# Four-layer graph network: relational convolutions, graph attention, residual layer norms

A Trainium2 kernel in raw Bass, and a series of changes to it. Each change is traced through the code, then its result is given.

The kernel runs a list of phases on five engines; after each phase every engine drains, adds one to `bar` and waits for all five. In a relational layer, PE multiplies node features by split weights to fill a table in DRAM, and a walk phase then sums the messages of `KP` steps. In the walk, Pool gathers each step's rows into the 32-slot `walk_ring`, ACT writes norm-scaled high halves, DVE writes the remaining low halves and the 0/1 `marks`, and PE multiplies both halves into one of eight PSUM banks. DVE adds each bank into the accumulator window named by `win`. Counting semaphores such as `got`, `high_ready`, `low_ready`, `step_done` and `added` order the engines within the walk.

## The inputs

The reference program's inputs, by name, type and shape:

~~~text
x: float32 [6250, 256]
src: int32 [100000]
dst: int32 [100000]
edge_attr_3: float32 [100000, 3]
edge_type_16: int32 [100000]
edge_type_20: int32 [100000]
edge_type_32: int32 [100000]
edge_weight1: float32 [100000, 1]
L0_gnn_bases: float32 [8, 256, 256]
L0_gnn_w_comp: float32 [32, 8]
L1_gnn_weight: float32 [16, 256, 256]
L1_gnn_gate_weight: float32 [16, 256, 1]
L2_gnn_W: float32 [256, 256]
L2_gnn_a_src: float32 [8, 32]
L2_gnn_a_dst: float32 [8, 32]
L2_gnn_edge_W: float32 [256, 3]
L2_gnn_edge_b: float32 [256]
L2_gnn_bias: float32 [256]
L3_gnn_weight: float32 [20, 256, 256]
~~~

## The kernel

This version passes the check below. Parts that the changes do not touch are left out, as marked.

~~~python
from contextlib import ExitStack
import concourse.bass as bass
from concourse import mybir
F32 = mybir.dt.float32
F32R = mybir.dt.float32r
I32 = mybir.dt.int32
U8 = mybir.dt.uint8
BF16 = mybir.dt.bfloat16
ALU = mybir.AluOpType
ACT = mybir.ActivationFunctionType
AX = mybir.AxisListType
P = 128
D = 256
HEADS, HD = 8, 32
HROW = HEADS * (HD + 1)
GROW = HEADS + D
W2C = D + 2 * HEADS
BASES = 8
R0, R1, R3 = 32, 16, 20
BIG = 1.0e30
EPS = 1e-5
G = 8
U = 2 * G
RH = 4
RU = RH * G
FIELDS = 9
DST, SRC, T32, T16, T20, NORM, ATTR = range(7)
def build(nc, x, edges, dst_last, bases, w_compT, w1, gate1T, w2, w2T, a_src, a_dst, edge_wT,
          edge_b, bias2, w3, ident_one, out, stop=None):
    N = out.shape[0]
    NWIN = x.shape[0] // P
    NW1 = -(-N // P)
    TILES = edges.shape[0]
    STEPS = TILES + NW1 - 1
    KP = -(-STEPS // RU) * RU
    KC = -(-KP // P)
    ITERS = KP // U
    RITERS = KP // RU
    QS = P // HEADS
    QM = KP // QS
    NSC = KP * HEADS
    BLK = 4
    assert NWIN % 2 == 0 and KP + G <= KC * P and KP % QS == 0 and QM % BLK == 0 and KP < 256 * 4
    table = nc.dram_tensor("table", (NWIN * P, R0 * D), F32).ap()
    w0_dram = nc.dram_tensor("w0_dram", (R0, D, D), F32).ap()
    attr_dram = nc.dram_tensor("attr_dram", (KC * P, 9, P), BF16).ap()
    place_dram = nc.dram_tensor("place_dram", (KP // G + 1, G * P), BF16).ap()
    rows_dram = nc.dram_tensor("rows_dram", (KP // G, P, G * GROW), F32).ap()
    gat_table = nc.dram_tensor("gat_table", (NWIN * P, GROW), F32).ap()
    with ExitStack() as ctx:
        def sb(name, shape, dt=F32):
            return ctx.enter_context(nc.sbuf_tensor(name, shape, dt))
        def sb_both(name, shape):
            with nc.sbuf_tensor(name, shape, F32) as plain:
                pass
            return plain, sb(name + "_r", shape, F32R)
        def sem(name):
            return ctx.enter_context(nc.semaphore(name))
        X = sb("X", [P, NWIN, D])
        A = sb("A", [P, 2 * NSC + 16])
# ... lines 61 to 79 left out
        S = sb("S", [P, G, HEADS])
# ... lines 81 to 83 left out
        ps = ctx.enter_context(nc.psum_tensor("ps", [P, 8, 512], F32))
        acc = A[:, 0:NWIN * GROW].rearrange("p (w c) -> p w c", c=GROW)
        UNIT = 3 * 512
        WHALF = 12 * 2 * D
# ... lines 88 to 95 left out
        place = work[:, 1024:2048].bitcast(BF16).rearrange("p (h c) -> p h c", h=2)
        def w_rel(rels, low):
            return W_r[:, low * WHALF:low * WHALF + 2 * rels * D].rearrange("p (c n) -> p c n", c=2)
        alpha = A[:, 0:NSC].rearrange("p (k h) -> p k h", h=HEADS)
        hbuf = W[:, 0:NWIN * HROW].rearrange("p (w c) -> p w c", c=HROW)
        w2ext = work[:, 1024:1024 + 2 * W2C].rearrange("p (c o) -> p c o", c=2)
        gate_w = work[:, 1536:1536 + 2 * R1].rearrange("p (c r) -> p c r", c=2)
        gat_stage = A[:, 0:2 * W2C].rearrange("p (u c) -> p u c", u=2)
        w2nat = onehot[:, 0:4, :].rearrange("p (c a) b -> p c (a b)", c=2)
        gat_rows = gat_table.rearrange("(w p) c -> w p c", p=P)
        def row_halves(more):
            m = more.rearrange("p (s c) -> p s c", c=GROW)
            return [ring[:, 0:G, :], ring[:, G:U, :], m[:, 0:G, :], m[:, G:U, :]]
        score_rows = row_halves(A[:, 2 * NSC - U * GROW:2 * NSC])
        sum_rows = row_halves(W[:, 0:U * GROW])
        walk_ring = W[:, 0:RU * D].rearrange("p (s c) -> p s c", c=D)
        halves = W_r[:, RU * D:RU * D + G * 2 * D].rearrange("p (s t c) -> p s t c", t=2, c=D)
        marks = W_r[:, RU * D + G * 2 * D:RU * D + G * 2 * D + G * P].rearrange("p (s e) -> p s e", e=P)
        LEAD = 2
        assert RU * D + G * 2 * D + G * P <= 2 * NSC
        assert NSC + 1280 + 4 * HROW <= 2 * NSC - U * GROW and U * GROW <= NSC
        alphaT = W[:, 0:NSC]
        keyT = W[:, NSC:2 * NSC]
        maxT = W[:, NSC:2 * NSC]
        penalty = A[:, 0:NSC + 1]
        prefix = A[:, NSC + 8:2 * NSC + 8]
        ex = W[:, NSC:2 * NSC].rearrange("p (k h) -> p k h", h=HEADS)
        span = KC * P
        dl_i = A[0:NW1, 0:TILES].bitcast(I32)
        dl_f = A[0:NW1, 800:800 + TILES]
        k_i = A[0:NW1, 1600:1600 + span].bitcast(I32)
        k_f = A[0:NW1, 2500:2500 + span]
# ... lines 128 to 145 left out
        IB = D // 4
        HB = IB // 2
# ... lines 148 to 151 left out
        def rowv(n, m):
            return work[0:1, n * P:(n + m) * P]
# ... lines 154 to 173 left out
            def __init__(self, weights, rels, r0, total, gated, spare, ahead):
                self.weights, self.rels, self.r0, self.total, self.gated, self.ahead = weights, rels, r0, total, gated, ahead
                self.banks = rels * D // 512
                self.makes_gates = gated and not spare
                self.norms = {R1: 0, R3: 2}.get(total) if not spare else None
                self.unit_banks = [range(0, -(-self.banks // 2)), range(-(-self.banks // 2), self.banks)]
                assert not gated or 4 * UNIT + 2 * rels * D <= 2 * NSC - NWIN * R1
                assert len(self.unit_banks[0]) * 512 <= UNIT and 2 * rels * D <= WHALF and self.banks <= (4 if gated else 6)
                self.raw = (A[:, 4 * UNIT:4 * UNIT + 2 * rels * D].rearrange("p (c n) -> p c n", c=2)
                            if spare else W[:, WHALF:WHALF + 2 * rels * D].rearrange("p (c n) -> p c n", c=2))
                self.table = table.rearrange("n c -> (n c)")[0:NWIN * P * total * D]
        class Walk:
            def __init__(self, name, rounds, rels, tcol, table_):
                self.rounds, self.rels, self.tcol, self.table = rounds, rels, tcol, table_
                self.ix_ready, self.onehot_ready, self.high_ready, self.low_ready, self.step_done, self.added = (
                    sem(f"{name}_{n}") for n in ("ix_ready", "onehot_ready", "high_ready", "low_ready", "step_done", "added"))
            def arrived(self, i):
                return i * 16 + (16 + 16 * self.rounds)
        def passes(weights, total, cuts, gated):
            made, r0 = [], total
            for n in reversed(range(len(cuts))):
                r0 -= cuts[n]
                made.insert(0, Pass(weights, cuts[n], r0, total, gated, n > 0, made[0] if made else None))
            assert r0 == 0
            return made
        p0 = passes(w0_dram, R0, (12, 10, 10), False)
        p1 = passes(w1, R1, (8, 8), True)
        p3 = passes(w3, R3, (10, 10), False)
# ... lines 202 to 210 left out
        walk1 = Walk("s1", RITERS, R1, 1, p1[0].table)
        walk3 = Walk("s3", 3 * RITERS, R3, 2, p3[0].table)
        gw = Walk("sg", 2 * RITERS, 1, 0, None)
        g_copied, g_turned, g_xt, g_out, g_row, g_hbuf = (sem("g_" + n) for n in (
            "copied", "turned", "xt", "out", "row", "hbuf"))
        g_stored = [sem(f"g_stored{u}") for u in range(2)]
        (a_targets, a_ones, a_encps, a_relu, a_hd, a_prod, a_red, a_alpha) = (
            sem("a_" + n) for n in ("targets", "ones", "encps", "relu", "hd", "prod", "red", "alpha"))
        a_attr = [sem(f"a_attr{h}") for h in range(2)]
        a_spill = [sem(f"a_spill{h}") for h in range(RH)]
        m_copied, m_turned, m_evac, m_exp, m_back, m_out, m_cols, m_row = (sem("m_" + n) for n in (
            "copied", "turned", "evac", "exp", "back", "out", "cols", "row"))
        b_row = [sem(f"b_row{h}") for h in range(RH)]
        b_exp, b_mult, b_onehot, b_done, b_added = (sem("b_" + n) for n in (
            "exp", "mult", "onehot", "done", "added"))
        def relational(ps_list, walk_):
            return [(part, p) for p in ps_list for part in ("split", "pass")] + [("walk", walk_)]
        PHASES = ([("setup", None), ("weights", p0[0])] + relational(p0, walk0) + [("norm", 0)] + relational(p1, walk1) +
                  [("norm", 1), ("heads", None), ("gat_rows", None), ("scores", None), ("softmax", None),
                   ("gather_sum", None), ("norm", 2)] + relational(p3, walk3) + [("norm", 3)])
        if stop is not None:
            PHASES = PHASES[:stop]
        def run(eng, parts):
            for n, (name, what) in enumerate(PHASES):
                if name in parts:
                    parts[name](what)
                eng.drain().then_inc(bar, 1)
                eng.wait_ge(bar, 5 * (n + 1))
        block = ctx.enter_context(nc.Block())
        @block.sync
        def _(sp):
            seen = [0]
            def load(dst, src):
                sp.dma_start(dst, src).then_inc(loaded, 16)
                seen[0] += 16
            def setup(_):
                load(dl_i, dst_last.partition_broadcast(NW1))
                sp.wait_ge(u_wsel, 1)
# ... lines 249 to 274 left out
            def load_raw(ps_):
                for c in range(2):
                    load(ps_.raw[:, c, :].rearrange("p (r o) -> p r o", o=D),
                         ps_.weights[ps_.r0:ps_.r0 + ps_.rels, c * P:(c + 1) * P, :].rearrange("r p o -> p r o"))
                if ps_.gated and ps_.r0 == 0:
                    load(gate_w[:, :, :], gate1T.rearrange("(c p) r -> p c r", p=P))
            def weights(ps_):
                load_raw(ps_)
                sp.wait_ge(loaded, seen[0])
# ... lines 284 to 321 left out
            def store_gat_rows(_):
                with sp.Fori(0, NWIN // 2) as i:
                    for u in range(2):
                        sp.wait_ge(g_row, i * 2 + (u + 3))
                        sp.dma_start(gat_rows[bass.ds(i * 2 + u, 1)].squeeze(0), gat_stage[:, u, 0:GROW]).then_inc(g_stored[u], 16)
                for u in range(2):
                    sp.wait_ge(g_stored[u], 16 * (NWIN // 2) + 16)
            def spill(_):
                sp.wait_ge(a_ones, 1)
                def attributes(i, h):
                    for j in range(3):
                        sp.dma_start(attrT[32 * j:32 * j + 9, h % 2, :].rearrange("c (k e) -> c k e", e=P),
                                     attr_dram[bass.ds(i * RU + h * G, G)].rearrange("k c e -> c k e")).then_inc(a_attr[h % 2], 16)
                    sp.dma_start(place[:, h % 2, :], place_dram[bass.ds(i * RH + h, 1)].squeeze(0).partition_broadcast(P)).then_inc(a_attr[h % 2], 16)
                attributes(0, 0)
                with sp.Fori(0, RITERS) as i:
                    for h in range(RH):
                        sp.wait_ge(a_hd, i * (2 * G) + ((h + 1) * G // 2 + G // 2))
                        attributes(i, h + 1)
                        for j in range(G):
                            sp.wait_ge(got[h * G + j], gw.arrived(i))
                        sp.dma_start(rows_dram[bass.ds(i * RH + h, 1)].squeeze(0).rearrange("p (s c) -> p s c", c=GROW),
                                     score_rows[h]).then_inc(a_spill[h], 16)
                for h in range(RH):
                    sp.wait_ge(a_spill[h], 16 * RITERS + 16)
            def load_bias(_):
                load(ring[:, 0, 0:D], bias2.partition_broadcast(P))
                sp.wait_ge(loaded, seen[0])
                sp.sem_inc(z_done, 1)
            def reload(_):
                with sp.Fori(0, RITERS) as i:
                    for h in range(RH):
                        sp.wait_ge(b_done, i * RU + (h * G + G))
                        sp.dma_start(sum_rows[h], rows_dram[bass.ds(i * RH + h, 1)].squeeze(0).rearrange("p (s c) -> p s c", c=GROW)
                                     ).then_inc(b_row[h], 16)
# ... lines 357 to 363 left out
        def _(pool):
            def setup(_):
                pool.iota(w128_i, [[0, 1]], base=0, channel_multiplier=P).then_inc(u_iota, 1)
                pool.iota(k_i, [[1, span]], base=0, channel_multiplier=0).then_inc(u_iota, 1)
                pool.iota(step_i, [[P, KC]], base=0, channel_multiplier=1).then_inc(u_iota, 1)
                pool.iota(iota[:, :], [[1, P]], base=0, channel_multiplier=0,
                          allow_small_or_imprecise_dtypes=True).then_inc(u_iota, 1)
                pool.iota(col[:, 7:8], [[0, 1]], base=0, channel_multiplier=1,
                          allow_small_or_imprecise_dtypes=True).then_inc(u_iota, 1)
                pool.memset(ident[:, :], 0.0).then_inc(u_ident, 1)
                pool.wait_ge(u_ident, 1)
                pool.affine_select(out=ident[:, :], in_=ident[:, :], compare_op=ALU.not_equal, fill=1.0,
                                   base=0, pattern=[[-1, P]], channel_multiplier=1).then_inc(u_ident, 1)
                pool.wait_ge(u_tile, 1)
                for c in range(KC):
                    pool.indirect_dma_start(out=rec[:, c, :, :].rearrange("p f e -> p (f e)").bitcast(I32), out_offset=None,
                                            in_=edges.rearrange("t f e -> t (f e)"),
                                            in_offset=bass.IndirectOffsetOnAxis(ap=tile_i[:, c:c + 1], axis=0)).then_inc(u_rec, 16)
                pool.wait_ge(u_rec, 16 * KC)
            def gather(src, places, wk, spilled=None):
                halves = len(places)
                with pool.Fori(0, KP // (halves * G)) as i:
                    for h, place_ in enumerate(places):
                        pool.wait_ge(wk.ix_ready, i * halves + (h + 1))
                        if spilled is not None:
                            pool.wait_ge(spilled[h], i * 16 + 16)
                        pool.sem_inc(claimed, 1)
                        for j in range(G):
                            pool.indirect_dma_start(out=place_[:, j, :], out_offset=None, in_=src,
                                                    in_offset=bass.IndirectOffsetOnAxis(ap=ix[:, h, j:j + 1], axis=0)
                                                    ).then_inc(got[h * G + j], 16)
            def walk(wk):
                src = wk.table.rearrange("(a o) -> a o", o=D)
                pool.wait_ge(wk.ix_ready, 1)
                for s in range(KP):
                    if s >= RU:
                        pool.wait_ge(wk.step_done, s - RU + 1)
                    pool.indirect_dma_start(out=walk_ring[:, s % RU, :], out_offset=None, in_=src,
                                            in_offset=bass.IndirectOffsetOnAxis(ap=idx[:, s:s + 1], axis=0)).then_inc(got[s % RU], 16)
            def scores(_):
                gather(gat_table, score_rows, gw, a_spill)
            def weigh(_):
                with pool.Fori(0, RITERS) as i:
                    for h, half in enumerate(sum_rows):
                        rows = half[:, :, HEADS:GROW].rearrange("p k (h d) -> p k h d", d=HD)
                        pool.wait_ge(b_exp, i * RH + (h + 1))
                        pool.tensor_tensor(rows, rows, half[:, :, 0:HEADS].unsqueeze(3).to_broadcast([P, G, HEADS, HD]),
                                           ALU.mult).then_inc(b_mult, 1)
            def add_bias(_):
                pool.wait_ge(z_done, 1)
                pool.tensor_tensor(X[:, :, :], X[:, :, :], ring[:, 0:1, 0:D].to_broadcast([P, NWIN, D]), ALU.add).then_inc(z_biased, 1)
            run(pool, {"setup": setup, "walk": walk, "scores": scores, "softmax": add_bias, "gather_sum": weigh})
        @block.vector
        def _(dve):
            done = [0]
            def ch(ins):
                ins.then_inc(dve_done, 1)
                done[0] += 1
                dve.wait_ge(dve_done, done[0])
            def setup(_):
                ch(dve.memset(wsel, 0.0))
                dve.sem_inc(u_wsel, 1)
# ... lines 426 to 461 left out
                for c in range(KC):
                    dve.tensor_scalar(rows32[:, c], recf[:, c, DST, :], tile_f[:, c:c + 1], -1.0, ALU.subtract, ALU.max).then_inc(u_rows, 1)
                dve.wait_ge(u_rows, KC)
                ch(dve.tensor_scalar(rows16, rows32, float(P), None, ALU.min))
# ... lines 466 to 469 left out
                ch(dve.memset(idx[:, KP:KP + RU], 0.0))
            def split(ps_):
                for b in range(ps_.banks):
                    bank = slice(b * 512, (b + 1) * 512)
                    low = w_rel(ps_.rels, 1)[:, :, bank]
                    dve.wait_ge(q_w_high, b + (1 + ps_.before["w_high"]))
                    dve.tensor_tensor(low, ps_.raw[:, :, bank], w_rel(ps_.rels, 0)[:, :, bank].bitcast(F32), ALU.subtract).then_inc(q_w_low, 1)
            def copies(ps_):
                def to_place(window, u):
                    if ps_.norms is not None:
                        normalise(window, xs[:, u, :], q_copied)
                        normalise(window)
                    else:
                        dve.tensor_copy(xs[:, u, :], X[:, bass.ds(window, 1), :].squeeze(1)).then_inc(q_copied, 1)
                def body(i, more):
                    for u in range(2):
                        turned = ps[:, 6 + u, 0:D].rearrange("p (c n) -> p c n", c=2)
                        dve.wait_ge(q_turned, i * 2 + (u + 1 + ps_.before["turned"]))
                        dve.tensor_copy(xt_high[:, u, :, :], turned).then_inc(q_xt_high, 1)
                        if more:
                            to_place(i * 2 + (u + 2), u)
                        dve.wait_ge(q_xt_high, i * 2 + (u + 1 + ps_.before["xt_high"]))
                        dve.tensor_tensor(xt_low[:, u, :, :], turned, xt_high[:, u, :, :].bitcast(F32), ALU.subtract).then_inc(q_xt_ready, 1)
                for u in range(2):
                    to_place(u, u)
# ... lines 495 to 497 left out
            def window_registers(i, h):
                _, regs = nc.values_load_multi_w_load_instructions(
                    win[0:1, bass.ds(i * U + h * G, G)], engines=[dve.engine], min_val=0, max_val=NWIN - 1,
                    skip_runtime_bounds_check_because="a step's window counts windows that have begun, at most all of them")
                return regs
            def steps(width, weighed, onehot_ready, step_done, added, granted):
                def build(s, j):
                    dve.tensor_scalar(onehot[:, j, :], iota[:, :], dloc[:, s], norm[:, s] if weighed else None, ALU.is_equal,
                                      ALU.mult if weighed else ALU.bypass).then_inc(onehot_ready, 1)
                for j in range(G):
                    build(slice(j, j + 1), j)
                with dve.Fori(0, ITERS) as i:
                    for h in range(2):
                        regs = window_registers(i, h)
                        for j in range(G):
                            dve.wait_ge(step_done, i * U + (h * G + j + 1 + granted))
                            build(bass.ds(i * U + (h * G + j + G), 1), j)
                            dve.wait_ge(added, i * U + (h * G + j + G))
                            a = acc[:, bass.ds(regs[j], 1), 0:width].squeeze(1)
                            dve.tensor_tensor(a, a, ps[:, j, 0:width], ALU.add).then_inc(added, 1)
                dve.wait_ge(added, KP + G)
                dve.wait_ge(onehot_ready, KP + G)
            def walk(wk):
                ch(dve.scalar_tensor_tensor(idx[:, 0:KP], srcf[:, :], float(wk.rels), types[:, wk.tcol, :], ALU.mult, ALU.add))
                dve.sem_inc(wk.ix_ready, 1)
                ch(dve.memset(A[:, 0:NWIN * GROW], 0.0))
                def mark(k):
                    return dve.tensor_scalar(marks[:, k % G, :], iota[:, :], dloc[:, k:k + 1], None, ALU.is_equal).then_inc(wk.onehot_ready, 1)
                def low(k):
                    dve.wait_ge(wk.high_ready, k + 1)
                    dve.scalar_tensor_tensor(halves[:, k % G, 1, :], walk_ring[:, k % RU, :], norm[:, k:k + 1],
                                             halves[:, k % G, 0, :].bitcast(F32), ALU.mult, ALU.subtract).then_inc(wk.low_ready, 1)
                for k in range(G):
                    mark(k)
                for k in range(LEAD):
                    low(k)
                def window_of(k):
                    _, (reg,) = nc.values_load_multi_w_load_instructions(
                        win[0:1, k:k + 1], engines=[dve.engine], min_val=0, max_val=NWIN - 1,
                        skip_runtime_bounds_check_because="a step's window counts windows that have begun, at most all of them")
                    return reg
                window = window_of(0)
                for s in range(KP):
                    if s + LEAD < KP:
                        low(s + LEAD)
                    if s + 1 < KP:
                        window_next = window_of(s + 1)
                    dve.wait_ge(wk.step_done, s + 1)
                    if s + G < KP:
                        mark(s + G)
                    if s:
                        dve.wait_ge(wk.added, s)
                    a = acc[:, bass.ds(window, 1), 0:D].squeeze(1)
                    dve.tensor_tensor(a, a, ps[:, s % G, 0:D], ALU.add).then_inc(wk.added, 1)
                    window = window_next
                dve.wait_ge(wk.added, KP)
            def normalise(window, to=None, done_=ln_normed):
                row = X[:, bass.ds(window, 1), :].squeeze(1)
                dve.tensor_scalar(row if to is None else to, row, stat[:, 0, bass.ds(window, 1)],
                                  stat[:, 2, bass.ds(window, 1)], ALU.subtract, ALU.mult).then_inc(done_, 1)
            def residual_norm(layer):
                mean, var, rstd = stat[:, 0, :], stat[:, 1, :], stat[:, 2, :]
                if layer == 1:
                    ch(dve.memset(small[:, :], 0.0))
                    ch(dve.memset(enc_w[:, :], 0.0))
                    dve.sem_inc(z_zero, 1)
                if layer == 2:
# ... lines 565 to 572 left out
                with dve.Fori(0, NWIN // 2) as i:
                    for u in range(2):
                        dve.bn_stats(row_stats[:, bass.ds(i * 2 + u, 1), :].squeeze(1),
                                     X[:, bass.ds(i * 2 + u, 1), :].squeeze(1)).then_inc(ln_stats, 1)
                dve.wait_ge(ln_stats, NWIN * (layer + 1))
                mean_e, dev_e, mean_o, dev_o = (row_stats[:, :, n] for n in (1, 2, 4, 5))
# ... lines 579 to 593 left out
            def heads(_):
                part, rest = A[0:96, 0:HROW // 2].bitcast(BF16), A[0:96, 512:512 + HROW]
                ch(dve.tensor_copy(part, enc_w[:, :]))
                ch(dve.tensor_copy(enc_b[0:32, :], part[0:32]))
                ch(dve.tensor_tensor(rest, enc_w[:, :], part, ALU.subtract))
                ch(dve.tensor_copy(part, rest))
                ch(dve.tensor_copy(enc_b[32:64, :], part[32:64]))
                ch(dve.tensor_tensor(rest, rest, part, ALU.subtract))
                ch(dve.tensor_copy(enc_b[64:96, :], rest[64:96]))
                for c in range(2):
                    dve.wait_ge(z_ps, c + 1)
                    ch(dve.tensor_copy(w2ext[:, c, 0:HEADS], ps[:, c, 0:HEADS]))
                    ch(dve.tensor_copy(w2ext[:, c, HEADS + D:W2C], ps[:, c, HEADS:2 * HEADS]))
            def gat_rows_(_):
                dve.sem_inc(g_hbuf, 2)
                with dve.Fori(0, NWIN // 2) as i:
                    for u in range(2):
                        dve.tensor_copy(xs[:, u, :], X[:, bass.ds(i * 2 + u, 1), :].squeeze(1)).then_inc(g_copied, 1)
                    for u in range(2):
                        dve.wait_ge(g_turned, i * 2 + (u + 1))
# ... lines 614 to 619 left out
            def scores(_):
                ch(dve.tensor_copy(idx[:, 0:KP], srcf[:, :]))
                for h in range(RH):
                    dve.tensor_copy(ix[:, h, :], idx[:, h * G:(h + 1) * G]).then_inc(gw.ix_ready, 1)
                ch(dve.memset(attrT[:, :, :], 0.0))
                for j in range(3):
# ... lines 626 to 631 left out
                def target_matrices(i, h):
                    dve.wait_ge(a_attr[h % 2], i * (64 * RH // 2) + (h // 2 * 64 + 64))
                    dve.tensor_scalar(targets[h % 2], place[:, h % 2, :], col[:, 7:8], None, ALU.is_equal).then_inc(a_targets, 1)
                target_matrices(0, 0)
                with dve.Fori(0, RITERS) as i:
                    for h in range(RH):
                        def reduce_pair(n, q):
                            dve.wait_ge(a_prod, n + 3)
                            if q == 0:
                                dve.wait_ge(a_alpha, i * RH + (h + 1))
                            dve.tensor_reduce(S[:, 2 * q:2 * q + 2, :], prod[:, q % 2].rearrange("p e (h d) -> p e h d", d=HD + 1),
                                              AX.X, ALU.add).then_inc(a_red, 1)
                        for q in range(4):
# ... lines 645 to 648 left out
                            dve.tensor_tensor(prod[:, q % 2], enc[:, q % 2], ps[:, 4 + 2 * (q % 2):6 + 2 * (q % 2), 0:HROW],
                                              ALU.mult).then_inc(a_prod, 1)
                            if q == 1:
                                target_matrices(i, h + 1)
# ... lines 653 to 656 left out
                        for j in range(G):
                            dve.wait_ge(got[h * G + j], gw.arrived(i))
                        dve.tensor_tensor(alpha[:, bass.ds(i * RU + h * G, G), :], S[:, :, :],
                                          score_rows[h][:, :, 0:HEADS], ALU.add).then_inc(a_alpha, 1)
                        dve.wait_ge(a_alpha, i * RH + (h + 2))
                        dve.tensor_copy(ix[:, h, :], idx[:, bass.ds(i * RU + (h * G + RU), G)]).then_inc(gw.ix_ready, 1)
                dve.wait_ge(gw.ix_ready, RH * RITERS + RH)
            def softmax(_):
                ch(dve.scalar_tensor_tensor(A[:, 0:NSC], A[:, 0:NSC], 0.2, A[:, 0:NSC], ALU.mult, ALU.max))
# ... lines 666 to 740 left out
            def gather_sum(_):
                dve.sem_inc(b_added, G)
                steps(GROW, False, b_onehot, b_done, b_added, RU)
# ... lines 744 to 746 left out
        def _(act):
            def setup(_):
                for m in range(32):
                    n = m // 4
                    act.wait_ge(u_wps, m + 1)
                    if m % 4 == 0 and n >= 2:
                        act.wait_ge(u_wst[n % 2], 64 * (n // 2))
                    act.activation(wout[:, n % 2, (m % 4) * 512:(m % 4 + 1) * 512], ps[:, 6 + m % 2, :], ACT.Copy).then_inc(u_wevac, 1)
            def split(ps_):
                for b in range(ps_.banks):
                    bank = slice(b * 512, (b + 1) * 512)
                    act.activation(w_rel(ps_.rels, 0)[:, :, bank], ps_.raw[:, :, bank], ACT.Copy).then_inc(q_w_high, 1)
            def evacuate(ps_):
                act.sem_inc(q_bank_free, ps_.banks)
                if ps_.gated:
# ... lines 762 to 764 left out
                with act.Fori(0, NWIN // 2) as i:
                    for u in range(2):
                        if ps_.gated:
# ... lines 768 to 771 left out
                            else:
                                act.activation(gate[:, u, :], of_window, ACT.Copy).then_inc(q_gate_ready, 1)
                            act.wait_ge(q_gate_ready, i * 2 + (u + 3 + ps_.before["gate_ready"]))
                        for v in range(2):
# ... lines 776 to 779 left out
                                act.wait_ge(q_bank_full, i * (2 * ps_.banks) + (u * ps_.banks + b + 1 + ps_.before["bank_full"]))
                                if ps_.gated:
                                    r = ps_.r0 + 2 * b
                                    act.activation(dst[:, 0:D], ps[:, b, 0:D], ACT.Copy, scale=gate[:, u, r:r + 1])
                                    ins = act.activation(dst[:, D:512], ps[:, b, D:512], ACT.Copy, scale=gate[:, u, r + 1:r + 2])
                                else:
                                    ins = act.activation(dst, ps[:, b, :], ACT.Copy)
                                ins.then_inc(q_bank_free, 1)
                            act.wait_ge(q_bank_free, i * (2 * ps_.banks) + ((u + 1) * ps_.banks + ps_.unit_banks[v][-1] + 1 + ps_.before["bank_free"]))
                            act.sem_inc(q_unit_full, 1)
                        if ps_.makes_gates:
                            act.activation(of_window, gate[:, u, :], ACT.Copy).then_inc(q_gates_kept, 1)
            def high_halves(wk):
                for s in range(KP):
                    if s >= G:
                        act.wait_ge(wk.step_done, s - G + 1)
                    act.wait_ge(got[s % RU], wk.arrived(s // RU))
                    act.activation(halves[:, s % G, 0, :], walk_ring[:, s % RU, :], ACT.Copy, scale=norm[:, s:s + 1]).then_inc(wk.high_ready, 1)
            def std(layer):
                act.wait_ge(ln_var, layer + 1)
                act.activation(stat[:, 2, :], stat[:, 1, :], ACT.Sqrt).then_inc(ln_std, 1)
            def gat_rows_(_):
                act.sem_inc(g_row, 2)
                for u in range(2):
                    act.sem_inc(g_stored[u], 16)
                with act.Fori(0, NWIN // 2) as i:
                    for u in range(2):
                        act.wait_ge(g_out, i * 2 + (u + 1))
                        act.wait_ge(g_stored[u], i * 16 + 16)
                        act.wait_ge(g_hbuf, i * 2 + (u + 1))
                        act.activation(gat_stage[:, u, :], ps[:, u, 0:W2C], ACT.Copy).then_inc(g_row, 1)
            def scores(_):
                act.sem_inc(a_relu, 2)
                for h in range(RH):
                    act.sem_inc(a_spill[h], 16)
                with act.Fori(0, ITERS) as i:
                    for q in range(G):
                        n, e = i * G + q, q % 2
                        act.wait_ge(a_encps, n + 1)
                        act.wait_ge(a_prod, n + 1)
                        act.activation(enc[:, e], ps[:, 2 * e:2 * e + 2, 0:HROW], ACT.Relu).then_inc(a_relu, 1)
            def softmax(_):
                act.sem_inc(m_evac, 2)
                with act.Fori(0, QM // BLK) as i:
                    act.wait_ge(m_turned, i + 2)
                    act.activation(W[:, bass.ds(i * 512, 512)], ps[:, 0, :], ACT.Copy).then_inc(m_evac, 1)
                    act.activation(W[:, bass.ds(i * 512 + NSC, 512)], ps[:, 1, :], ACT.Copy).then_inc(m_evac, 1)
                with act.Fori(0, QM // BLK) as i:
                    act.wait_ge(m_back, i + 1)
                    act.activation(work[:, 0:512], W[:, bass.ds(i * 512, 512)], ACT.Exp).then_inc(m_exp, 1)
            def exps(_):
                with act.Fori(0, RITERS) as i:
                    for h in range(RH):
                        act.wait_ge(b_row[h], i * 16 + 16)
                        act.activation(sum_rows[h][:, :, 0:HEADS], ex[:, bass.ds(i * RU + h * G, G), :], ACT.Copy).then_inc(b_exp, 1)
            run(act, {"setup": setup, "split": split, "pass": evacuate, "walk": high_halves, "norm": std, "gat_rows": gat_rows_,
                      "scores": scores, "softmax": softmax, "gather_sum": exps})
        @block.tensor
        def _(pe):
            def setup(_):
                pe.wait_ge(u_below, 1)
                for c in range(2):
                    pe.matmul(ps[:, c, 0:span // 2], ones_rows, below[:, c * (span // 2):(c + 1) * (span // 2)], start=True, stop=True)
                for c in range(KC):
                    ins = pe.matmul(ps[:, 2, c:c + 1], below[:, c * P:(c + 1) * P], ones_col, start=True, stop=True)
                ins.then_inc(u_win, 1)
                pe.wait_ge(u_wrow, 64)
                for m in range(32):
                    if m % 16 == 0:
                        pe.wait_ge(u_half, 64 * (m // 16 + 1))
                    if m >= 2:
                        pe.wait_ge(u_wevac, m - 1)
                    pe.matmul(ps[:, 6 + m % 2, :], wsel, basesS[:, (m % 16) * 512:(m % 16 + 1) * 512], start=True, stop=True).then_inc(u_wps, 1)
                pe.wait_ge(u_recf, 1)
                pe.wait_ge(u_ident, 2)
# ... lines 855 to 860 left out
            def turn(i, copied, turned_):
                for u in range(2):
                    pe.wait_ge(copied, i * 2 + (u + 1))
                    for c in range(2):
                        ins = pe.transpose(ps[:, 6 + u, c * P:(c + 1) * P], xs[:, u, c * P:(c + 1) * P], ident[:, :])
                    ins.then_inc(turned_, 1)
            def products(ps_):
                high, low = w_rel(ps_.rels, 0), w_rel(ps_.rels, 1)
                def turn_window(n, u):
                    pe.wait_ge(q_copied, n + (1 + ps_.before["copied"]))
                    for c in range(2):
                        ins = pe.transpose(ps[:, 6 + u, c * P:(c + 1) * P], xs[:, u, c * P:(c + 1) * P], ident[:, :])
                    ins.then_inc(q_turned, 1)
                def body(i, more):
                    for u in range(2):
                        pe.wait_ge(q_xt_ready, i * 2 + (u + 1 + ps_.before["xt_ready"]))
                        if ps_.makes_gates:
                            pe.wait_ge(q_gate_ready, i * 2 + (u + 1 + ps_.before["gate_ready"]))
                            for n in range(4):
                                ins = pe.matmul(ps[:, 4 + u, 0:R1], (xt_high, xt_low)[n // 2][:, u, n % 2, :].bitcast(F32), gate_w[:, n % 2, :],
                                                start=(n == 0), stop=(n == 3))
                            ins.then_inc(q_gate_full, 1)
                        for b in range(ps_.banks):
                            pe.wait_ge(q_bank_free, i * (2 * ps_.banks) + (u * ps_.banks + b + 1 + ps_.before["bank_free"]))
                            terms = [(xt_high, high, c) for c in range(2)] + [(xt_high, low, c) for c in range(2)] + [(xt_low, high, c) for c in range(2)]
                            for n, (rows, w, c) in enumerate(terms):
                                ins = pe.matmul(ps[:, b, :], rows[:, u, c, :], w[:, c, b * 512:(b + 1) * 512],
                                                start=(n == 0), stop=(n == len(terms) - 1))
                            ins.then_inc(q_bank_full, 1)
                        if more:
                            turn_window(i * 2 + (u + 2), u)
                for u in range(2):
                    turn_window(u, u)
                with pe.Fori(0, NWIN // 2 - 1) as i:
                    body(i, True)
                body(NWIN // 2 - 1, False)
            def walk(wk):
                for s in range(KP):
                    pe.wait_ge(wk.onehot_ready, s + 1)
                    pe.wait_ge(wk.low_ready, s + 1)
                    if s >= G:
                        pe.wait_ge(wk.added, s - G + 1)
                    pe.matmul(ps[:, s % G, 0:D], marks[:, s % G, :], halves[:, s % G, 0, :], start=True, stop=False)
                    pe.matmul(ps[:, s % G, 0:D], marks[:, s % G, :], halves[:, s % G, 1, :], start=False, stop=True).then_inc(wk.step_done, 1)
            def heads(_):
                for c in range(2):
                    for k in range(2):
                        ins = pe.matmul(ps[:, c, 0:2 * HEADS], w2nat[:, k, c * P:(c + 1) * P], small[:, 16 * k:16 * k + 16],
                                        start=(k == 0), stop=(k == 1))
                    ins.then_inc(z_ps, 1)
            def gat_rows_(_):
                with pe.Fori(0, NWIN // 2) as i:
                    turn(i, g_copied, g_turned)
                    for u in range(2):
                        pe.wait_ge(g_xt, i * 2 + (u + 1))
                        pe.wait_ge(g_row, i * 2 + (u + 1))
                        for c in range(2):
                            ins = pe.matmul(ps[:, u, 0:W2C], xt[:, u, c, :], w2ext[:, c, :], start=(c == 0), stop=(c == 1))
                        ins.then_inc(g_out, 1)
            def scores(_):
                pe.sem_inc(a_hd, G)
                targets = [onehot, targets1[:, :].rearrange("p (k e) -> p k e", e=P)]
                with pe.Fori(0, RITERS) as i:
                    for h in range(RH):
                        _, regs = nc.values_load_multi_w_load_instructions(
                            win[0:1, bass.ds(i * RU + h * G, G)], engines=[pe.engine], min_val=0, max_val=NWIN - 1,
                            skip_runtime_bounds_check_because="a step's window counts windows that have begun, at most all of them")
                        pe.wait_ge(a_attr[h % 2], i * (64 * RH // 2) + (h // 2 * 64 + 64))
                        for q in range(4):
                            n, e = i * (2 * G) + (h * 4 + q), q % 2
# ... lines 931 to 935 left out
                            if q == 0:
                                pe.wait_ge(a_targets, i * RH + (h + 1))
                            pe.wait_ge(a_prod, n + 1)
                            for k in range(2):
# ... lines 940 to 968 left out
            def gather_sum(_):
                pe.sem_inc(b_done, RU)
                with pe.Fori(0, RITERS) as i:
                    for h in range(RH):
                        pe.wait_ge(b_mult, i * RH + (h + 1))
                        for j in range(G):
                            s = i * RU + (h * G + j)
                            pe.wait_ge(b_onehot, s + 1)
                            pe.wait_ge(b_added, s + 1)
                            pe.matmul(ps[:, j, 0:GROW], onehot[:, j, :], sum_rows[h][:, j, :], start=True, stop=True).then_inc(b_done, 1)
            run(pe, {"setup": setup, "pass": products, "walk": walk, "heads": heads, "gat_rows": gat_rows_,
                     "scores": scores, "softmax": softmax, "gather_sum": gather_sum})
def kernel(**inputs):
# ... lines 982 to 985 left out
    E, N = v["dst"].shape[0], v["x"].shape[0]
    tiles = -(-E // P)
    pad = tiles * P - E
    def edge_rows(a, fill=0):
        return np.pad(np.ascontiguousarray(a), (0, pad), constant_values=fill).view(np.int32).reshape(tiles, 1, P)
# ... lines 991 to 1005 left out
    args = {k: nc.dram_tensor("in_" + k, a.shape, mybir.dt.from_np(a.dtype), kind="ExternalInput").ap() for k, a in arrays.items()}
    out = nc.dram_tensor("out_0", (N, D), F32, kind="ExternalOutput").ap()
# ... lines 1008 to 1011 left out
~~~

## The check

Each version is built for the chip and then run in the instruction-level simulator with its race detector on. The run must end, and the outputs must be finite and agree with the reference within bounds. A version can fail by a data race (a PSUM bank conflict among them), a semaphore race, a deadlock, NaN or inf, wrong values, a read of memory that it has not written, or a refusal by the build. The simulator fills memory that was never written with NaN and refuses most reads of bytes that still belong to an earlier tile.

## Change 1, to the kernel above

~~~diff
--- before.py
+++ after.py
@@ -109,10 +109,6 @@
         score_rows = row_halves(A[:, 2 * NSC - U * GROW:2 * NSC])
         sum_rows = row_halves(W[:, 0:U * GROW])
         walk_ring = W[:, 0:RU * D].rearrange("p (s c) -> p s c", c=D)
-        halves = W_r[:, RU * D:RU * D + G * 2 * D].rearrange("p (s t c) -> p s t c", t=2, c=D)
-        marks = W_r[:, RU * D + G * 2 * D:RU * D + G * 2 * D + G * P].rearrange("p (s e) -> p s e", e=P)
-        LEAD = 2
-        assert RU * D + G * 2 * D + G * P <= 2 * NSC
         assert NSC + 1280 + 4 * HROW <= 2 * NSC - U * GROW and U * GROW <= NSC
         alphaT = W[:, 0:NSC]
         keyT = W[:, NSC:2 * NSC]
@@ -185,8 +181,8 @@
         class Walk:
             def __init__(self, name, rounds, rels, tcol, table_):
                 self.rounds, self.rels, self.tcol, self.table = rounds, rels, tcol, table_
-                self.ix_ready, self.onehot_ready, self.high_ready, self.low_ready, self.step_done, self.added = (
-                    sem(f"{name}_{n}") for n in ("ix_ready", "onehot_ready", "high_ready", "low_ready", "step_done", "added"))
+                self.ix_ready, self.onehot_ready, self.step_done, self.added = (
+                    sem(f"{name}_{n}") for n in ("ix_ready", "onehot_ready", "step_done", "added"))
             def arrived(self, i):
                 return i * 16 + (16 + 16 * self.rounds)
         def passes(weights, total, cuts, gated):
@@ -521,35 +517,23 @@
                 ch(dve.scalar_tensor_tensor(idx[:, 0:KP], srcf[:, :], float(wk.rels), types[:, wk.tcol, :], ALU.mult, ALU.add))
                 dve.sem_inc(wk.ix_ready, 1)
                 ch(dve.memset(A[:, 0:NWIN * GROW], 0.0))
-                def mark(k):
-                    return dve.tensor_scalar(marks[:, k % G, :], iota[:, :], dloc[:, k:k + 1], None, ALU.is_equal).then_inc(wk.onehot_ready, 1)
-                def low(k):
-                    dve.wait_ge(wk.high_ready, k + 1)
-                    dve.scalar_tensor_tensor(halves[:, k % G, 1, :], walk_ring[:, k % RU, :], norm[:, k:k + 1],
-                                             halves[:, k % G, 0, :].bitcast(F32), ALU.mult, ALU.subtract).then_inc(wk.low_ready, 1)
-                for k in range(G):
-                    mark(k)
-                for k in range(LEAD):
-                    low(k)
-                def window_of(k):
-                    _, (reg,) = nc.values_load_multi_w_load_instructions(
-                        win[0:1, k:k + 1], engines=[dve.engine], min_val=0, max_val=NWIN - 1,
-                        skip_runtime_bounds_check_because="a step's window counts windows that have begun, at most all of them")
-                    return reg
-                window = window_of(0)
+                for j in range(G):
+                    dve.tensor_scalar(onehot[:, j, :], iota[:, :], dloc[:, j:j + 1], norm[:, j:j + 1], ALU.is_equal,
+                                      ALU.mult).then_inc(wk.onehot_ready, 1)
                 for s in range(KP):
-                    if s + LEAD < KP:
-                        low(s + LEAD)
-                    if s + 1 < KP:
-                        window_next = window_of(s + 1)
+                    if s % 16 == 0:
+                        _, regs = nc.values_load_multi_w_load_instructions(
+                            win[0:1, s:s + 16], engines=[dve.engine], min_val=0, max_val=NWIN - 1,
+                            skip_runtime_bounds_check_because="a step's window counts windows that have begun, at most all of them")
                     dve.wait_ge(wk.step_done, s + 1)
                     if s + G < KP:
-                        mark(s + G)
+                        b = slice(s + G, s + G + 1)
+                        dve.tensor_scalar(onehot[:, s % G, :], iota[:, :], dloc[:, b], norm[:, b], ALU.is_equal,
+                                          ALU.mult).then_inc(wk.onehot_ready, 1)
                     if s:
                         dve.wait_ge(wk.added, s)
-                    a = acc[:, bass.ds(window, 1), 0:D].squeeze(1)
+                    a = acc[:, bass.ds(regs[s % 16], 1), 0:D].squeeze(1)
                     dve.tensor_tensor(a, a, ps[:, s % G, 0:D], ALU.add).then_inc(wk.added, 1)
-                    window = window_next
                 dve.wait_ge(wk.added, KP)
             def normalise(window, to=None, done_=ln_normed):
                 row = X[:, bass.ds(window, 1), :].squeeze(1)
@@ -789,12 +773,6 @@
                             act.sem_inc(q_unit_full, 1)
                         if ps_.makes_gates:
                             act.activation(of_window, gate[:, u, :], ACT.Copy).then_inc(q_gates_kept, 1)
-            def high_halves(wk):
-                for s in range(KP):
-                    if s >= G:
-                        act.wait_ge(wk.step_done, s - G + 1)
-                    act.wait_ge(got[s % RU], wk.arrived(s // RU))
-                    act.activation(halves[:, s % G, 0, :], walk_ring[:, s % RU, :], ACT.Copy, scale=norm[:, s:s + 1]).then_inc(wk.high_ready, 1)
             def std(layer):
                 act.wait_ge(ln_var, layer + 1)
                 act.activation(stat[:, 2, :], stat[:, 1, :], ACT.Sqrt).then_inc(ln_std, 1)
@@ -832,7 +810,7 @@
                     for h in range(RH):
                         act.wait_ge(b_row[h], i * 16 + 16)
                         act.activation(sum_rows[h][:, :, 0:HEADS], ex[:, bass.ds(i * RU + h * G, G), :], ACT.Copy).then_inc(b_exp, 1)
-            run(act, {"setup": setup, "split": split, "pass": evacuate, "walk": high_halves, "norm": std, "gat_rows": gat_rows_,
+            run(act, {"setup": setup, "split": split, "pass": evacuate, "norm": std, "gat_rows": gat_rows_,
                       "scores": scores, "softmax": softmax, "gather_sum": exps})
         @block.tensor
         def _(pe):
@@ -896,12 +874,11 @@
                 body(NWIN // 2 - 1, False)
             def walk(wk):
                 for s in range(KP):
+                    pe.wait_ge(got[s % RU], wk.arrived(s // RU))
                     pe.wait_ge(wk.onehot_ready, s + 1)
-                    pe.wait_ge(wk.low_ready, s + 1)
                     if s >= G:
                         pe.wait_ge(wk.added, s - G + 1)
-                    pe.matmul(ps[:, s % G, 0:D], marks[:, s % G, :], halves[:, s % G, 0, :], start=True, stop=False)
-                    pe.matmul(ps[:, s % G, 0:D], marks[:, s % G, :], halves[:, s % G, 1, :], start=False, stop=True).then_inc(wk.step_done, 1)
+                    pe.matmul(ps[:, s % G, 0:D], onehot[:, s % G, :], walk_ring[:, s % RU, :], start=True, stop=True).then_inc(wk.step_done, 1)
             def heads(_):
                 for c in range(2):
                     for k in range(2):
~~~

This change drops `halves`, `marks` and ACT's part of the walk, so that PE multiplies a norm-weighted `onehot` directly by `walk_ring`, and DVE loads sixteen window registers at a time. Two things are to be checked: whether each `walk_ring` slot has landed before PE reads it and is refilled only afterwards, and whether each `onehot` slot holds its own step's matrix until that step's matmul finishes.

Pool gathers step s into `walk_ring[:, s % RU, :]`, one of 32 slots, and adds 16 to `got[s % RU]`. PE's `pe.wait_ge(got[s % RU], wk.arrived(s // RU))` asks for that slot's total through step s. One transfer per slot is in flight, and the Trainium skill ("DMA: Bandwidth & Descriptors") says that the full 16 means all data has landed. From s = 32 Pool waits for `wk.step_done` at s - 31, an increment attached to the matmul, and PE is now the ring's only reader. Matmuls complete in program order (the Trainium skill, "TensorE: Matmul & The Clock Gate"), so a refill follows the last read.

DVE builds `onehot` for steps 0 to 7. It then writes step s + 8 into slot s % 8 only after `dve.wait_ge(wk.step_done, s + 1)`. The same page calls DVE's queue strict FIFO, so `onehot_ready` at s + 1 covers step s's build. Each slot therefore keeps its matrix until its matmul ends. `regs[s % 16]` comes from the block of `win` that holds s, and ACT still adds to `bar`.

Verdict: it passes the check.

Result: the version passed the check.

## Change 2, on top of change 1

This one passes the check and is taken as given; a later change starts from it.

~~~diff
--- before.py
+++ after.py
@@ -773,6 +773,12 @@
                             act.sem_inc(q_unit_full, 1)
                         if ps_.makes_gates:
                             act.activation(of_window, gate[:, u, :], ACT.Copy).then_inc(q_gates_kept, 1)
+            def high_halves(wk):
+                for s in range(KP):
+                    if s >= G:
+                        act.wait_ge(wk.step_done, s - G + 1)
+                    act.wait_ge(got[s % RU], wk.arrived(s // RU))
+                    act.activation(halves[:, s % G, 0, :], walk_ring[:, s % RU, :], ACT.Copy, scale=norm[:, s:s + 1]).then_inc(wk.high_ready, 1)
             def std(layer):
                 act.wait_ge(ln_var, layer + 1)
                 act.activation(stat[:, 2, :], stat[:, 1, :], ACT.Sqrt).then_inc(ln_std, 1)
~~~

## Change 3, to the kernel above

~~~diff
--- before.py
+++ after.py
@@ -896,12 +896,11 @@
                 body(NWIN // 2 - 1, False)
             def walk(wk):
                 for s in range(KP):
+                    pe.wait_ge(got[s % RU], wk.arrived(s // RU))
                     pe.wait_ge(wk.onehot_ready, s + 1)
-                    pe.wait_ge(wk.low_ready, s + 1)
                     if s >= G:
                         pe.wait_ge(wk.added, s - G + 1)
-                    pe.matmul(ps[:, s % G, 0:D], marks[:, s % G, :], halves[:, s % G, 0, :], start=True, stop=False)
-                    pe.matmul(ps[:, s % G, 0:D], marks[:, s % G, :], halves[:, s % G, 1, :], start=False, stop=True).then_inc(wk.step_done, 1)
+                    pe.matmul(ps[:, s % G, 0:D], onehot[:, s % G, :], walk_ring[:, s % RU, :], start=True, stop=True).then_inc(wk.step_done, 1)
             def heads(_):
                 for c in range(2):
                     for k in range(2):
~~~

This change makes PE's `walk` wait on `got` instead of `wk.low_ready` and issue one matmul of `onehot` by `walk_ring` in place of two on `marks` and `halves`. Two things are to be checked: whether `onehot[:, s % G, :]` holds step s's weighted matrix when PE reads it, and whether `wk.step_done` still implies that `high_halves` and `low` have finished with the `walk_ring` slot Pool refills.

DVE's `walk` is unchanged: `mark(k)` writes an unweighted comparison into `marks[:, k % G, :]` and adds one to `wk.onehot_ready`. `onehot` is written by `build` in `steps`, which `gather_sum` calls, and `PHASES` places that phase after the first two walks. At step 0 of the first walk, PE's wait on `got[0]` is met by the gather and its wait on `onehot_ready` by `mark(0)`. Neither speaks for `onehot`. The matmul then reads `onehot[:, 0, :]`, a slot that none of the walks printed here fills, and the simulator refuses the read of unwritten bytes. A chip would multiply leftover bytes, so its sums would be wrong.

Pool refills slot 0 at s = 32, once `wk.step_done` is 1. Step 0's matmul no longer waits for `low_ready`, so it can finish while ACT's `high_halves` and DVE's `low` have still to read that slot. The refill is a second fault, a race with both reads. It needs a finished step 0 matmul, the very instruction that reads `onehot`, so the unwritten read is met first.

Verdict: it reads memory that it has not written, or goes out of bounds.

Result: the version read memory that it had not written, or went out of bounds.

~~~text
RuntimeError: Attempt to read data for sbuf tensor onehot (id: 17) accessed memory that's partially uninitialized
~~~

## Change 4, on top of change 2

~~~diff
--- before.py
+++ after.py
@@ -109,6 +109,10 @@
         score_rows = row_halves(A[:, 2 * NSC - U * GROW:2 * NSC])
         sum_rows = row_halves(W[:, 0:U * GROW])
         walk_ring = W[:, 0:RU * D].rearrange("p (s c) -> p s c", c=D)
+        halves = W_r[:, RU * D:RU * D + G * 2 * D].rearrange("p (s t c) -> p s t c", t=2, c=D)
+        marks = W_r[:, RU * D + G * 2 * D:RU * D + G * 2 * D + G * P].rearrange("p (s e) -> p s e", e=P)
+        LEAD = 2
+        assert RU * D + G * 2 * D + G * P <= 2 * NSC
         assert NSC + 1280 + 4 * HROW <= 2 * NSC - U * GROW and U * GROW <= NSC
         alphaT = W[:, 0:NSC]
         keyT = W[:, NSC:2 * NSC]
@@ -181,8 +185,8 @@
         class Walk:
             def __init__(self, name, rounds, rels, tcol, table_):
                 self.rounds, self.rels, self.tcol, self.table = rounds, rels, tcol, table_
-                self.ix_ready, self.onehot_ready, self.step_done, self.added = (
-                    sem(f"{name}_{n}") for n in ("ix_ready", "onehot_ready", "step_done", "added"))
+                self.ix_ready, self.onehot_ready, self.high_ready, self.low_ready, self.step_done, self.added = (
+                    sem(f"{name}_{n}") for n in ("ix_ready", "onehot_ready", "high_ready", "low_ready", "step_done", "added"))
             def arrived(self, i):
                 return i * 16 + (16 + 16 * self.rounds)
         def passes(weights, total, cuts, gated):
@@ -816,7 +820,7 @@
                     for h in range(RH):
                         act.wait_ge(b_row[h], i * 16 + 16)
                         act.activation(sum_rows[h][:, :, 0:HEADS], ex[:, bass.ds(i * RU + h * G, G), :], ACT.Copy).then_inc(b_exp, 1)
-            run(act, {"setup": setup, "split": split, "pass": evacuate, "norm": std, "gat_rows": gat_rows_,
+            run(act, {"setup": setup, "split": split, "pass": evacuate, "walk": high_halves, "norm": std, "gat_rows": gat_rows_,
                       "scores": scores, "softmax": softmax, "gather_sum": exps})
         @block.tensor
         def _(pe):
@@ -880,11 +884,12 @@
                 body(NWIN // 2 - 1, False)
             def walk(wk):
                 for s in range(KP):
-                    pe.wait_ge(got[s % RU], wk.arrived(s // RU))
                     pe.wait_ge(wk.onehot_ready, s + 1)
+                    pe.wait_ge(wk.low_ready, s + 1)
                     if s >= G:
                         pe.wait_ge(wk.added, s - G + 1)
-                    pe.matmul(ps[:, s % G, 0:D], onehot[:, s % G, :], walk_ring[:, s % RU, :], start=True, stop=True).then_inc(wk.step_done, 1)
+                    pe.matmul(ps[:, s % G, 0:D], marks[:, s % G, :], halves[:, s % G, 0, :], start=True, stop=False)
+                    pe.matmul(ps[:, s % G, 0:D], marks[:, s % G, :], halves[:, s % G, 1, :], start=False, stop=True).then_inc(wk.step_done, 1)
             def heads(_):
                 for c in range(2):
                     for k in range(2):
~~~

This change restores the `halves` and `marks` views, the `high_ready` and `low_ready` semaphores, ACT's `high_halves` entry and PE's two-matmul `walk`, and leaves DVE's `walk` as it was. Two things are to be checked: whether `wk.low_ready` is raised for each step at which PE waits on it, and whether `marks` and `halves[:, s % G, 1, :]` are written before the matmuls that read them.

DVE's `walk` builds `onehot[:, j, :]` for steps 0 to 7, which takes `wk.onehot_ready` to 8, and its loop raises only `onehot_ready` and `added`. ACT's `high_halves` raises `high_ready`, Pool raises `got`, and PE raises `step_done`. None of these four parts adds to `low_ready`. At s = 0 PE passes its wait on `onehot_ready` and stops at `pe.wait_ge(wk.low_ready, s + 1)`, which needs 1 and finds 0.

`marks` and `halves[:, s % G, 1, :]` have no writer in the walk either, since DVE fills `onehot` instead. That is a second fault, but both matmuls stand behind the wait on `low_ready`, so the wait is met first.

`step_done` therefore stays at 0, because PE's second matmul never issues. DVE waits for 1 at its step 0. ACT writes the high halves of steps 0 to 7 and waits for 1 at s = 8. Pool gathers steps 0 to 31 and waits for 1 at s = 32. These four engines never reach their drains, `bar` cannot complete the phase, and the first walk deadlocks.

Verdict: it deadlocks.

Result: the version deadlocked.

~~~text
DeadlockException: Deadlock detected!
simulate(): machine quiescent with 10 timeline(s) still parked — deadlock:
  The program has branches, so an instruction said to be still to come may never run.
  Core 0: PE is stuck at I-52292 (Matmult, kernel.py:891): s0_low_ready (Sem183) is 0 and must be >= 1. Nothing found on this core adds to it.
  Core 0: PL is stuck at I-993 (RegisterMove, just before kernel.py:401): s0_step_done (Sem184) is 0 and must be >= 1. PE I-52293 (Matmult, kernel.py:892) would add 1, but comes 1 instruction after I-52292, where PE is stuck; 831 more instructions would add to it.
[cut]
~~~
